# Transposing the pooled features with fp32 PE transposes instead of split-precision identity matmuls, with the semaphore waits around them reworked

A Trainium2 kernel in raw Bass, reviewed for correctness before it was run.

## The reference

~~~python
import numpy as np
import jax
import jax.numpy as jnp
def _softmax(x, axis=-1):
    return jax.nn.softmax(x, axis=axis)
def _gelu(x):
    return jax.nn.gelu(x, approximate=True)
def _silu(x):
    return jax.nn.silu(x)
def _sigmoid(x):
    return jax.nn.sigmoid(x)
def _layernorm(x, axis=-1, eps=1e-5):
    m = jnp.mean(x, axis=axis, keepdims=True)
    v = jnp.var(x, axis=axis, keepdims=True)
    return (x - m) / jnp.sqrt(v + eps)
def _scatter_add(tgt, idx, src, axis=0):
    return tgt.at[idx].add(src)
def _segment_sum(src, seg, n):
    return jax.ops.segment_sum(src, seg, n)
kernel_name = 'mk_conv_seq_d1_conv_nchw256_07e6e9'
def setup_inputs(seed: int = 0):
    np.random.seed(seed)
    _w = jnp.asarray
    def _rec_inputs():
        import jax
        import jax.numpy as jnp
        _gk = jax.random.key(seed)
        x = -0.0002422 + 1 * jax.random.normal(jax.random.fold_in(_gk, 1), (64, 256, 64, 25), jnp.float32)
        return x
    x = _rec_inputs()
    def _L0_conv_setup():
        import jax, jax.numpy as jnp
        import numpy as np
        PSP_SIZES = (1, 4, 8, 16)
        def conv1x1(x, w, b):
            return jnp.einsum('bctv,oc->botv', x, w) + b[None, :, None, None]
        def psp(feats):
            n, c, t, v = feats.shape
            f = feats.reshape(n * v, c, t)
            outs = []
            for s in PSP_SIZES:
                p = f.reshape(n * v, c, s, t // s).mean(axis=-1)
                outs.append(p.reshape(n, c, s * v))
            return jnp.concatenate(outs, axis=-1)
        key = jax.random.key(seed)
        ks = jax.random.split(key, 8)
        B, C, T, V = (64, 256, 64, 25)
        C2 = C // 2
        std = 0.02
        return {'x': jax.random.normal(ks[0], (B, C, T, V), dtype=jnp.float32), 'g_w': jax.random.normal(ks[1], (C2, C), dtype=jnp.float32) * std, 'g_b': jnp.zeros((C2,), dtype=jnp.float32), 'theta_w': jax.random.normal(ks[2], (C2, C), dtype=jnp.float32) * std, 'theta_b': jnp.zeros((C2,), dtype=jnp.float32), 'W_w': jax.random.normal(ks[3], (C, C2), dtype=jnp.float32) * std, 'W_b': jnp.zeros((C,), dtype=jnp.float32), 'bn_gamma': jnp.ones((C,), dtype=jnp.float32), 'bn_beta': jnp.zeros((C,), dtype=jnp.float32), 'bn_mean': jnp.zeros((C,), dtype=jnp.float32), 'bn_var': jnp.ones((C,), dtype=jnp.float32)}
    _L0_conv_all = _L0_conv_setup()
    _L0_conv_in = {k: v for k, v in _L0_conv_all.items() if k in ('g_w', 'g_b', 'theta_w', 'theta_b', 'W_w', 'W_b', 'bn_gamma', 'bn_beta', 'bn_mean', 'bn_var', )}
    del _L0_conv_all
    return {
        "x": x,
        "L0_conv_g_w": _L0_conv_in["g_w"],
        "L0_conv_g_b": _L0_conv_in["g_b"],
        "L0_conv_theta_w": _L0_conv_in["theta_w"],
        "L0_conv_theta_b": _L0_conv_in["theta_b"],
        "L0_conv_W_w": _L0_conv_in["W_w"],
        "L0_conv_W_b": _L0_conv_in["W_b"],
        "L0_conv_bn_gamma": _L0_conv_in["bn_gamma"],
        "L0_conv_bn_beta": _L0_conv_in["bn_beta"],
        "L0_conv_bn_mean": _L0_conv_in["bn_mean"],
        "L0_conv_bn_var": _L0_conv_in["bn_var"],
    }
def reference(x, L0_conv_g_w, L0_conv_g_b, L0_conv_theta_w, L0_conv_theta_b, L0_conv_W_w, L0_conv_W_b, L0_conv_bn_gamma, L0_conv_bn_beta, L0_conv_bn_mean, L0_conv_bn_var):
    import jax
    import jax.numpy as jnp
    def _L0_conv_ref(x, g_w, g_b, theta_w, theta_b, W_w, W_b, bn_gamma, bn_beta, bn_mean, bn_var):
        import jax, jax.numpy as jnp
        import numpy as np
        PSP_SIZES = (1, 4, 8, 16)
        def conv1x1(x, w, b):
            return jnp.einsum('bctv,oc->botv', x, w) + b[None, :, None, None]
        def psp(feats):
            n, c, t, v = feats.shape
            f = feats.reshape(n * v, c, t)
            outs = []
            for s in PSP_SIZES:
                p = f.reshape(n * v, c, s, t // s).mean(axis=-1)
                outs.append(p.reshape(n, c, s * v))
            return jnp.concatenate(outs, axis=-1)
        B, C, T, V = x.shape
        C2 = C // 2
        eps = 1e-05
        g_x = psp(conv1x1(x, g_w, g_b))
        phi = g_x
        g_perm = jnp.swapaxes(g_x, 1, 2)
        theta = conv1x1(x, theta_w, theta_b).reshape(B, C2, T * V)
        theta = jnp.swapaxes(theta, 1, 2)
        f = jnp.einsum('bnc,bcs->bns', theta, phi)
        f = jax.nn.softmax(f, axis=-2)
        y = jnp.einsum('bns,bsc->bnc', f, g_perm)
        y = jax.nn.softmax(y, axis=-2)
        y = jnp.swapaxes(y, 1, 2).reshape(B, C2, T, V)
        y = conv1x1(y, W_w, W_b)
        z = y + x
        inv = jax.lax.rsqrt(bn_var + eps)
        z = (z - bn_mean[None, :, None, None]) * (inv * bn_gamma)[None, :, None, None] + bn_beta[None, :, None, None]
        return jax.nn.relu(z)
    def _gn(v, G=32, eps=1e-5):
        B_, C_, H_, W_ = v.shape
        g = v.reshape(B_, G, C_ // G, H_, W_)
        m = jnp.mean(g, axis=(2, 3, 4), keepdims=True)
        s = jnp.var(g, axis=(2, 3, 4), keepdims=True)
        return ((g - m) / jnp.sqrt(s + eps)).reshape(v.shape)
    def _ln_c(v, eps=1e-6):
        m = jnp.mean(v, axis=1, keepdims=True)
        s = jnp.var(v, axis=1, keepdims=True)
        return (v - m) / jnp.sqrt(s + eps)
    def _ln_t(v, eps=1e-5):
        m = jnp.mean(v, axis=-1, keepdims=True)
        s = jnp.var(v, axis=-1, keepdims=True)
        return (v - m) / jnp.sqrt(s + eps)
    def _to_tokens(v):
        B_, C_, H_, W_ = v.shape
        return v.reshape(B_, C_, H_ * W_).transpose(0, 2, 1)
    def _from_tokens(t, like):
        B_, C_, H_, W_ = like.shape
        return t.transpose(0, 2, 1).reshape(B_, C_, H_, W_)
    x = _L0_conv_ref(x, L0_conv_g_w, L0_conv_g_b, L0_conv_theta_w, L0_conv_theta_b, L0_conv_W_w, L0_conv_W_b, L0_conv_bn_gamma, L0_conv_bn_beta, L0_conv_bn_mean, L0_conv_bn_var)
    return x
_drawn_inputs = setup_inputs
def setup_inputs(seed=0):
    import zlib
    import numpy as np
    out = dict(_drawn_inputs(seed))
    spreads = {'L0_conv_g_b': (0.0, 0.8),
     'L0_conv_theta_b': (0.0, 0.1),
     'L0_conv_W_b': (0.0, 0.1),
     'L0_conv_bn_gamma': (1.0, 0.2),
     'L0_conv_bn_beta': (0.0, 0.1),
     'L0_conv_bn_mean': (0.0, 0.1),
     'L0_conv_bn_var': (1.0, 0.2)}
    factors = {'L0_conv_g_w': 8.0, 'L0_conv_theta_w': 8.0, 'L0_conv_W_w': 8.0}
    for name, (base, spread) in spreads.items():
        noise = np.random.default_rng([zlib.crc32(name.encode()), seed]).standard_normal(out[name].shape)
        drawn = base * np.exp(spread * noise) if base else spread * noise
        out[name] = jnp.asarray(drawn.astype(out[name].dtype))
    for name, factor in factors.items():
        out[name] = (out[name] * factor).astype(out[name].dtype)
    return out
~~~

## The kernel before

This version passed the check below.

~~~python
from contextlib import ExitStack
import concourse.bass as bass
from concourse import mybir
F32 = mybir.dt.float32
F32R = mybir.dt.float32r
ALU = mybir.AluOpType
ACT = mybir.ActivationFunctionType
AX = mybir.AxisListType
P = 128
POOLS = (1, 4, 8, 16)
BN_EPS = 1e-5
XHALVES = 7
def psp_nonlocal_kernel(nc, x, g_wT, g_b, theta_wT, theta_b, W_wT, bn_params, out):
    B, C, T, V = x.shape
    C2 = g_wT.shape[1]
    N = T * V
    CH = C // P
    assert C == CH * P and C2 == P and CH == 2
    NC = 4
    CW = N // NC
    S = V * sum(POOLS)
    ST = -(-S // P)
    SR = -(-S // ST)
    SP = ST * SR
    GT = 2
    GC = ST // GT
    GROUPS = NC * GC
    SLOTS = 4
    DVE_GROUPS = (4, 7, 10)
    EARLY = 4
    BANK = 512
    assert CW <= BANK and N == NC * CW and ST == GC * GT and GROUPS % SLOTS == 0
    level_at, at = {}, 0
    for s in POOLS:
        level_at[s] = (at, at + V * s)
        at += V * s
    COARSE = level_at[POOLS[-1]][0]
    FINE = V * POOLS[-1]
    WINDOW = T // POOLS[-1]
    assert WINDOW == 4
    PYRAMID = [FINE >> i for i in range(1, POOLS[-1].bit_length())]
    ctx = ExitStack()
    with ctx:
        def sb(name, shape, dt=F32):
            return ctx.enter_context(nc.sbuf_tensor(name, shape, dt))
        def sem(name):
            return ctx.enter_context(nc.semaphore(name))
        x_ring = sb("x_ring", [P, XHALVES, N])
        pair_sums = sb("pair_sums", [P, CH, N // 2])
        quad_sums = sb("quad_sums", [P, CH, FINE])
        phi = sb("phi", [P, SP])
        phi_sums = sb("phi_sums", [P, COARSE])
        sums_8 = sb("sums_8", [P, PYRAMID[2]])
        mean_scale = sb("mean_scale", [P, COARSE])
        phi_hi = sb("phi_hi", [P, 2, SP], F32R)
        phi_lo = sb("phi_lo", [P, 2, SP], F32R)
        theta_hi = sb("theta_hi", [P, N], F32R)
        theta_lo = sb("theta_lo", [P, N], F32R)
        gT = sb("gT", [P, 2, ST * P])
        gT_hi = sb("gT_hi", [P, ST * P], F32R)
        gT_lo = sb("gT_lo", [P, ST * P], F32R)
        probs = sb("probs", [P, 2, ST, N])
        probs_hi = sb("probs_hi", [P, SLOTS, GT, CW], F32R)
        probs_lo = sb("probs_lo", [P, SLOTS, GT, CW], F32R)
        neg_max = sb("neg_max", [P, ST])
        half_max = sb("half_max", [P, 2])
        zhalf = sb("zhalf", [P, 2, ST])
        zsum = sb("zsum", [P, ST])
        zinv = sb("zinv", [P, ST])
        y_sb = sb("y_sb", [P, N])
        ychunk_max = sb("ychunk_max", [P, NC])
        yneg_max = sb("yneg_max", [P, 1])
        yzsum = sb("yzsum", [P, 1])
        yzinv = sb("yzinv", [P, 1])
        gw_sb = sb("gw_sb", [P, CH, C2])
        tw_sb = sb("tw_sb", [P, CH, C2])
        Ww_sb = sb("Ww_sb", [P, C])
        Ww_hi = sb("Ww_hi", [P, C], F32R)
        Ww_lo = sb("Ww_lo", [P, C], F32R)
        gb_sb = sb("gb_sb", [P, 1])
        tb_sb = sb("tb_sb", [P, 1])
        bn = sb("bn", [P, 5, CH])
        bn_exp = sb("bn_exp", [P, CH])
        bn_inv = sb("bn_inv", [P, CH])
        bn_a = sb("bn_a", [P, CH])
        bn_c = sb("bn_c", [P, CH])
        ident = sb("ident", [P, P])
        ident_r = sb("ident_r", [P, P], F32R)
        f_ps = ctx.enter_context(nc.psum_tensor("f_ps", [P, NC, BANK], F32))
        pair_a = ctx.enter_context(nc.psum_tensor("pair_a", [P, 2, BANK], F32))
        pair_b = ctx.enter_context(nc.psum_tensor("pair_b", [P, 2, BANK], F32))
        f_front, f_back = f_ps[:, 0:2, :], f_ps[:, 2:4, :]
        theta_ps = (pair_b, pair_a)
        g_ps = pair_a
        y_ps = pair_b
        out_ps = (pair_b, f_front, pair_b, pair_a)
        TPB = ST // 2
        assert ST % 2 == 0 and TPB * P <= BANK and FINE <= BANK and COARSE <= BANK
        x_landed = [[sem(f"x_landed_{parity}_{h}") for h in range(CH)] for parity in ("even", "odd")]
        weights_landed = sem("weights_landed")
        ident_made = sem("ident_made")
        bn_step = sem("bn_step")
        consts_ready = sem("consts_ready")
        pads_cleared = sem("pads_cleared")
        pool_step = sem("pool_step")
        pair_upper_ready = sem("pair_upper_ready")
        quads_ready = sem("quads_ready")
        phi_fine_ready = sem("phi_fine_ready")
        phi_ready = sem("phi_ready")
        g_ready = sem("g_ready")
        phi_hi_ready = sem("phi_hi_ready")
        phi_lo_ready = sem("phi_lo_ready")
        gT_ready = sem("gT_ready")
        gT_saved = sem("gT_saved")
        theta_ready = sem("theta_ready")
        theta_hi_ready = sem("theta_hi_ready")
        theta_lo_ready = sem("theta_lo_ready")
        f_ready = sem("f_ready")
        halves_ready = sem("halves_ready")
        max_ready = sem("max_ready")
        probs_ready = sem("probs_ready")
        zsum_ready = sem("zsum_ready")
        zinv_ready = sem("zinv_ready")
        gT_hi_step = sem("gT_hi_step")
        gT_parts_ready = sem("gT_parts_ready")
        group_hi_ready = sem("group_hi_ready")
        group_lo_ready = sem("group_lo_ready")
        group_lo_ready_dve = sem("group_lo_ready_dve")
        group_used = sem("group_used")
        y_saved = sem("y_saved")
        ymax_ready = sem("ymax_ready")
        yexp_ready = sem("yexp_ready")
        yzinv_ready = sem("yzinv_ready")
        y_hi_ready = sem("y_hi_ready")
        y_lo_ready = sem("y_lo_ready")
        W_hi_ready = sem("W_hi_ready")
        W_parts_ready = sem("W_parts_ready")
        o_ready = sem("o_ready")
        res_added = sem("res_added")
        relu_done = sem("relu_done")
        stored = [sem("stored_lower"), sem("stored_upper")]
        x_dram = x.rearrange("b (h p) t v -> b p h (t v)", p=P)
        out_dram = out.rearrange("b (h p) t v -> b h p (t v)", p=P)
        def x_half(b, h):
            return x_ring[:, bass.ds((CH * b + h) % XHALVES, 1), :].rearrange("p o n -> p (o n)")
        def chunk(c, n=1):
            return slice(c * CW, (c + n) * CW)
        def tile(t):
            return slice(t * SR, (t + 1) * SR)
        def group_of(g, parity):
            t = GT * (g % GC)
            return probs[0:SR, parity, t:t + GT, chunk(g // GC)]
        Y_SLOT = [SLOTS - 2, SLOTS - 1]
        assert GT == 2
        WEIGHT_DMAS = 6
        LAST = B - 1
        block = ctx.enter_context(nc.Block())
        @block.sync
        def _(sp):
            BACK = [-(-(XHALVES - h) // CH) for h in range(CH)]
            FREES = [(h - XHALVES) % CH for h in range(CH)]
            def load_x(b, h, parity):
                if type(b) is not int or b >= BACK[h]:
                    sp.wait_ge(stored[FREES[h]], 16 * (b - BACK[h] + 1))
                sp.dma_start(x_half(b, h), x_dram[b, :, h]).then_inc(x_landed[parity][h], 16)
            def store(b, h):
                sp.wait_ge(relu_done, 4 * b + 2 * h + 2)
                sp.dma_start(out_dram[b, h], x_half(b, h)).then_inc(stored[h], 16)
            for b in range(2):
                for h in range(CH):
                    load_x(b, h, b)
            for h in range(CH):
                sp.wait_ge(x_landed[0][h], 16)
                load_x(2, h, 0)
            sp.wait_ge(x_landed[1][0], 16)
            load_x(3, 0, 1)
            def store_and_load(p, parity):
                store(p - 1, 0)
                load_x(p + 2, 1, parity)
                store(p - 1, 1)
                load_x(p + 3, 0, 1 - parity)
            with sp.Fori(1, LAST - 3, 2) as p:
                store_and_load(p, 1)
                store_and_load(p + 1, 0)
            store(LAST - 3, 0)
            load_x(LAST, 1, LAST % 2)
            store(LAST - 3, 1)
            for b in (LAST - 2, LAST - 1, LAST):
                for h in range(CH):
                    store(b, h)
            for h in range(CH):
                sp.wait_ge(stored[h], 16 * B)
        @block.gpsimd
        def _(pool):
            nc.gpsimd.memset(ident[:], 0.0).then_inc(pool_step, 1)
            nc.gpsimd.memset(bn_exp[:], -0.5).then_inc(pool_step, 1)
            for s in POOLS[:-1]:
                last = nc.gpsimd.memset(mean_scale[:, level_at[s][0]:level_at[s][1]], float(s) / POOLS[-1])
            last.then_inc(pool_step, 1)
            pool.wait_ge(pool_step, 3)
            nc.gpsimd.affine_select(out=ident[:], in_=ident[:], compare_op=ALU.not_equal, fill=1.0, base=0,
                                    pattern=[[-1, P]], channel_multiplier=1).then_inc(ident_made, 1)
            pool.wait_ge(bn_step, 1)
            nc.gpsimd.tensor_tensor(bn_inv[:], bn_inv[:], bn_exp[:], ALU.pow).then_inc(bn_step, 1)
            SETUP_STEPS = 3
            HALVINGS = len(PYRAMID)
            STEPS = 1 + HALVINGS
            def pair_lower(b, parity, turn):
                pool.wait_ge(x_landed[parity][0], 16 * turn)
                if type(b) is not int or b > 0:
                    pool.wait_ge(quads_ready, b)
                src = x_half(b, 0)
                nc.gpsimd.tensor_tensor(pair_sums[:, 0, :], src[:, 0::2], src[:, 1::2],
                                        ALU.add).then_inc(pool_step, 1)
            def quads(b):
                if type(b) is not int or b > 0:
                    pool.wait_ge(g_ready, b)
                pool.wait_ge(pool_step, SETUP_STEPS + STEPS * b + 1)
                pool.wait_ge(pair_upper_ready, b + 1)
                nc.gpsimd.tensor_tensor(quad_sums[:], pair_sums[:, :, 0::2], pair_sums[:, :, 1::2],
                                        ALU.add).then_inc(quads_ready, 1)
            def coarse_phi(b):
                pool.wait_ge(phi_fine_ready, b + 1)
                def sums(s):
                    return phi_sums[:, level_at[s][0]:level_at[s][1]]
                src = phi[:, COARSE:S]
                for i, dst in enumerate((sums(8), sums(4), sums_8[:], sums(1))):
                    if i > 0:
                        pool.wait_ge(pool_step, SETUP_STEPS + STEPS * b + i + 1)
                    nc.gpsimd.tensor_tensor(dst, src[:, 0::2], src[:, 1::2], ALU.add).then_inc(pool_step, 1)
                    src = dst
                pool.wait_ge(pool_step, SETUP_STEPS + STEPS * (b + 1))
                nc.gpsimd.tensor_tensor(phi[:, 0:COARSE], phi_sums[:], mean_scale[:],
                                        ALU.mult).then_inc(phi_ready, 1)
            def save_phi_lo(b, parity):
                pool.wait_ge(phi_hi_ready, b + 1)
                nc.gpsimd.tensor_tensor(phi_lo[:, parity, :], phi[:], phi_hi[:, parity, :].bitcast(F32),
                                        ALU.subtract).then_inc(phi_lo_ready, 1)
            def group_lo(b, g, parity):
                if g in DVE_GROUPS:
                    return
                pool.wait_ge(group_hi_ready, GROUPS * b + g + 1)
                nc.gpsimd.tensor_tensor(probs_lo[0:SR, g % SLOTS], group_of(g, parity),
                                        probs_hi[0:SR, g % SLOTS].bitcast(F32),
                                        ALU.subtract).then_inc(group_lo_ready, 1)
            def phase(p, parity, turn, with_last=True, with_next=True):
                for g in range(SLOTS, GROUPS):
                    if with_last:
                        group_lo(p - 1, g, 1 - parity)
                if with_next:
                    pair_lower(p + 1, 1 - parity, turn)
                    quads(p + 1)
                    coarse_phi(p + 1)
                    save_phi_lo(p + 1, 1 - parity)
                for g in range(SLOTS):
                    group_lo(p, g, parity)
            pair_lower(0, 0, 1)
            quads(0)
            coarse_phi(0)
            save_phi_lo(0, 0)
            phase(0, 0, 1, with_last=False)
            with pool.Fori(1, LAST, 2) as p:
                phase(p, 1, (p + 1) // 2 + 1)
                phase(p + 1, 0, (p + 1) // 2 + 1)
            phase(LAST, LAST % 2, 0, with_next=False)
            for g in range(SLOTS, GROUPS):
                group_lo(LAST, g, LAST % 2)
        @block.tensor
        def _(pe):
            def make_g(b):
                pe.wait_ge(quads_ready, b + 1)
                for h in range(CH):
                    mm = nc.tensor.matmul(g_ps[:, 0, 0:FINE], gw_sb[:, h, :], quad_sums[:, h, :],
                                          start=(h == 0), stop=(h == CH - 1))
                mm.then_inc(g_ready, 1)
            def transpose_phi(b, parity):
                pe.wait_ge(phi_hi_ready, b + 1)
                pe.wait_ge(phi_lo_ready, b + 1)
                for t in range(ST):
                    dst = f_back[0:SR, t // TPB, (t % TPB) * P:(t % TPB + 1) * P]
                    nc.tensor.matmul(dst, phi_hi[:, parity, tile(t)], ident_r[:], start=True, stop=False)
                    mm = nc.tensor.matmul(dst, phi_lo[:, parity, tile(t)], ident_r[:], start=False, stop=True)
                mm.then_inc(gT_ready, 1)
            def make_theta(b, pair):
                for c in range(2):
                    for h in range(CH):
                        cols = x_half(b, h)[:, chunk(2 * pair + c)]
                        mm = nc.tensor.matmul(theta_ps[pair][:, c, 0:CW], tw_sb[:, h, :], cols,
                                              start=(h == 0), stop=(h == CH - 1))
                mm.then_inc(theta_ready, 1)
            def scores(b, t, parity):
                for c in range(NC):
                    if t > 0 and c % 2 == 0:
                        pe.wait_ge(probs_ready, 2 * (ST * b + t - 1) + c // 2 + 1)
                    if t == 0 and c == 0 and (type(b) is not int or b > 1):
                        pe.wait_ge(res_added, 4 * (b - 2) + 2)
                    if t == 0 and c == 2:
                        pe.wait_ge(gT_saved, b + 1)
                    if t == 0 and c % 2 == 0:
                        pe.wait_ge(theta_hi_ready, 2 * b + c // 2 + 1)
                        pe.wait_ge(theta_lo_ready, 2 * b + c // 2 + 1)
                    dst = f_ps[0:SR, c, 0:CW]
                    hi, lo = phi_hi[:, parity, tile(t)], phi_lo[:, parity, tile(t)]
                    nc.tensor.matmul(dst, hi, theta_hi[:, chunk(c)], start=True, stop=False)
                    nc.tensor.matmul(dst, hi, theta_lo[:, chunk(c)], start=False, stop=False)
                    mm = nc.tensor.matmul(dst, lo, theta_hi[:, chunk(c)], start=False, stop=True)
                    if c % 2 == 1:
                        mm.then_inc(f_ready, 1)
            def make_y(b, c):
                if c == 0:
                    pe.wait_ge(gT_parts_ready, b + 1)
                    if type(b) is not int or b > 0:
                        pe.wait_ge(res_added, 4 * b - 1)
                if c >= 2:
                    pe.wait_ge(y_saved, 4 * b + c - 1)
                for q in range(GC):
                    g = GC * c + q
                    pe.wait_ge(group_hi_ready, GROUPS * b + g + 1)
                    if g in DVE_GROUPS:
                        pe.wait_ge(group_lo_ready_dve, len(DVE_GROUPS) * b + DVE_GROUPS.index(g) + 1)
                    else:
                        before = sum(q < g for q in range(GROUPS) if q not in DVE_GROUPS)
                        pe.wait_ge(group_lo_ready, (GROUPS - len(DVE_GROUPS)) * b + before + 1)
                    for i in range(GT):
                        t = GT * q + i
                        dst = y_ps[:, c % 2, 0:CW]
                        hi, lo = gT_hi[0:SR, t * P:(t + 1) * P], gT_lo[0:SR, t * P:(t + 1) * P]
                        p_hi, p_lo = probs_hi[0:SR, g % SLOTS, i], probs_lo[0:SR, g % SLOTS, i]
                        nc.tensor.matmul(dst, hi, p_hi, start=(t == 0), stop=False)
                        nc.tensor.matmul(dst, lo, p_hi, start=False, stop=False)
                        mm = nc.tensor.matmul(dst, hi, p_lo, start=False, stop=(t == ST - 1))
                    mm.then_inc(group_used, 1)
            def make_out(b, k):
                h, pair = k // 2, k % 2
                if k < 2:
                    pe.wait_ge(y_hi_ready, 2 * b + pair + 1)
                    pe.wait_ge(y_lo_ready, 2 * b + pair + 1)
                hi, lo = Ww_hi[:, h * P:(h + 1) * P], Ww_lo[:, h * P:(h + 1) * P]
                for c in range(2):
                    dst = out_ps[k][:, c, 0:CW]
                    y_hi, y_lo = probs_hi[:, Y_SLOT[pair], c], probs_lo[:, Y_SLOT[pair], c]
                    nc.tensor.matmul(dst, hi, y_hi, start=True, stop=False)
                    nc.tensor.matmul(dst, lo, y_hi, start=False, stop=False)
                    mm = nc.tensor.matmul(dst, hi, y_lo, start=False, stop=True)
                mm.then_inc(o_ready, 1)
            def end_of_phase(p, parity, with_last, with_next):
                if with_next:
                    pe.wait_ge(phi_fine_ready, p + 2)
                    make_theta(p + 1, 1)
                if with_last:
                    pe.wait_ge(W_parts_ready, p)
                    if with_next:
                        pe.wait_ge(theta_hi_ready, 2 * (p + 1) + 1)
                        pe.wait_ge(theta_lo_ready, 2 * (p + 1) + 1)
                    make_out(p - 1, 0)
                has_batch = type(p) is not int or 0 <= p < B
                if with_last:
                    if has_batch:
                        pe.wait_ge(probs_ready, 2 * ST * (p + 1) - 1)
                    make_out(p - 1, 1)
                if has_batch:
                    pe.wait_ge(probs_ready, 2 * ST * (p + 1))
                if with_next:
                    transpose_phi(p + 1, 1 - parity)
                if with_last:
                    pe.wait_ge(res_added, 4 * (p - 1) + 1)
                    make_out(p - 1, 2)
                    if with_next:
                        pe.wait_ge(theta_hi_ready, 2 * (p + 1) + 2)
                        pe.wait_ge(theta_lo_ready, 2 * (p + 1) + 2)
                    make_out(p - 1, 3)
            def phase(p, parity, turn=0, with_last=True, with_next=True):
                for t in range(ST):
                    scores(p, t, parity)
                    if with_last and t < NC:
                        make_y(p - 1, t)
                    if with_next and t == NC:
                        for h in range(CH):
                            pe.wait_ge(x_landed[1 - parity][h], 16 * turn)
                        if with_last:
                            pe.wait_ge(y_saved, 4 * p)
                        make_theta(p + 1, 0)
                        if type(p) is not int or p > 1:
                            pe.wait_ge(res_added, 4 * (p - 1))
                        make_g(p + 1)
                end_of_phase(p, parity, with_last, with_next)
            pe.wait_ge(consts_ready, 3)
            for h in range(CH):
                pe.wait_ge(x_landed[0][h], 16)
            make_theta(0, 0)
            make_g(0)
            end_of_phase(-1, 1, False, True)
            phase(0, 0, 1, with_last=False)
            phase(1, 1, 2)
            phase(2, 0, 2)
            with pe.Fori(3, LAST, 2) as p:
                phase(p, 1, (p + 1) // 2 + 1)
                phase(p + 1, 0, (p + 1) // 2 + 1)
            phase(LAST, LAST % 2, with_next=False)
            for c in range(NC):
                make_y(LAST, c)
            pe.wait_ge(y_saved, 4 * B)
            end_of_phase(B, 0, True, False)
        @block.scalar
        def _(act):
            act.dma_start(gw_sb[:], g_wT.rearrange("(h p) o -> p h o", p=P)).then_inc(weights_landed, 16)
            act.dma_start(tw_sb[:], theta_wT.rearrange("(h p) o -> p h o", p=P)).then_inc(weights_landed, 16)
            act.dma_start(Ww_sb[:], W_wT).then_inc(weights_landed, 16)
            act.dma_start(gb_sb[:], g_b.rearrange("(p o) -> p o", o=1)).then_inc(weights_landed, 16)
            act.dma_start(tb_sb[:], theta_b.rearrange("(p o) -> p o", o=1)).then_inc(weights_landed, 16)
            act.dma_start(bn[:], bn_params).then_inc(weights_landed, 16)
            act.wait_ge(weights_landed, 16 * WEIGHT_DMAS)
            nc.scalar.mul(gw_sb[:], gw_sb[:], 1.0 / WINDOW).then_inc(consts_ready, 1)
            act.wait_ge(ident_made, 1)
            nc.scalar.copy(ident_r[:], ident[:]).then_inc(consts_ready, 1)
            def save_phi_fine(b):
                act.wait_ge(g_ready, b + 1)
                if type(b) is not int or b > 0:
                    act.wait_ge(phi_lo_ready, b)
                nc.scalar.activation(phi[:, COARSE:S], g_ps[:, 0, 0:FINE], ACT.Identity,
                                     bias=gb_sb[:, 0:1]).then_inc(phi_fine_ready, 1)
            def save_phi_hi(b, parity):
                act.wait_ge(phi_ready, b + 1)
                nc.scalar.copy(phi_hi[:, parity, :], phi[:]).then_inc(phi_hi_ready, 1)
            def save_gT(b, parity):
                act.wait_ge(gT_ready, b + 1)
                nc.scalar.copy(gT[0:SR, parity, :].rearrange("p (a n) -> p a n", a=2),
                               f_back[0:SR, :, 0:TPB * P]).then_inc(gT_saved, 1)
            def save_theta_hi(b, pair):
                act.wait_ge(theta_ready, 2 * b + pair + 1)
                nc.scalar.activation(theta_hi[:, chunk(2 * pair, 2)].rearrange("p (c n) -> p c n", c=2),
                                     theta_ps[pair][:, :, 0:CW], ACT.Identity,
                                     bias=tb_sb[:, 0:1]).then_inc(theta_hi_ready, 1)
            def exponentials(b, t, parity):
                act.wait_ge(max_ready, ST * b + t + 1)
                for half in range(2):
                    nc.scalar.activation(
                        probs[0:SR, parity, t, chunk(2 * half, 2)].rearrange("p (c n) -> p c n", c=2),
                        f_ps[0:SR, 2 * half:2 * half + 2, 0:CW], ACT.Exp, bias=neg_max[0:SR, t:t + 1],
                        accum_out=zhalf[0:SR, half, t:t + 1]).then_inc(probs_ready, 1)
            def group_hi(b, g, parity):
                if g < SLOTS:
                    act.wait_ge(probs_ready, 2 * ST * (b + 1))
                    if g in Y_SLOT and (type(b) is not int or b > 0):
                        act.wait_ge(o_ready, 4 * (b - 1) + 3 + Y_SLOT.index(g))
                else:
                    act.wait_ge(group_used, GROUPS * b + g - SLOTS + 1)
                nc.scalar.copy(probs_hi[0:SR, g % SLOTS], group_of(g, parity)).then_inc(group_hi_ready, 1)
            def y_exponentials(b):
                act.wait_ge(ymax_ready, b + 1)
                nc.scalar.activation(y_sb[:], y_sb[:], ACT.Exp, bias=yneg_max[:, 0:1],
                                     accum_out=yzsum[:, 0:1]).then_inc(yexp_ready, 1)
            def y_hi(b, pair):
                act.wait_ge(yexp_ready, b + 1)
                nc.scalar.copy(probs_hi[:, Y_SLOT[pair]],
                               y_sb[:, chunk(2 * pair, 2)].rearrange("p (c n) -> p c n", c=2)
                               ).then_inc(y_hi_ready, 1)
            def relu(b, k):
                h, pair = k // 2, k % 2
                act.wait_ge(res_added, 4 * b + k + 1)
                cols = x_half(b, h)[:, chunk(2 * pair, 2)]
                nc.scalar.activation(cols, cols, ACT.Relu, bias=bn_c[:, h:h + 1],
                                     scale=bn_a[:, h:h + 1]).then_inc(relu_done, 1)
            def groups_hi(b, groups, parity):
                for g in groups:
                    group_hi(b, g, parity)
            def phase(p, parity, with_last=True, with_next=True):
                if with_last:
                    group_hi(p - 1, 10, 1 - parity)
                exponentials(p, 2, parity)
                if with_last:
                    groups_hi(p - 1, range(11, GROUPS), 1 - parity)
                exponentials(p, 3, parity)
                if with_last:
                    y_exponentials(p - 1)
                    y_hi(p - 1, 0)
                exponentials(p, 4, parity)
                if with_last:
                    y_hi(p - 1, 1)
                if with_next:
                    save_phi_fine(p + 1)
                    act.wait_ge(f_ready, 2 * ST * (p + 1))
                    save_theta_hi(p + 1, 0)
                    save_phi_hi(p + 1, 1 - parity)
                exponentials(p, 5, parity)
                if with_next:
                    save_theta_hi(p + 1, 1)
                groups_hi(p, range(2), parity)
                if with_next:
                    save_gT(p + 1, 1 - parity)
                if with_last:
                    relu(p - 1, 0)
                    relu(p - 1, 1)
                groups_hi(p, range(2, 5), parity)
                if with_next:
                    exponentials(p + 1, 0, 1 - parity)
                group_hi(p, 5, parity)
                if with_last:
                    relu(p - 1, 2)
                groups_hi(p, range(6, 8), parity)
                if with_next:
                    exponentials(p + 1, 1, 1 - parity)
                groups_hi(p, range(8, 10), parity)
                if with_last:
                    relu(p - 1, 3)
            save_theta_hi(0, 0)
            save_phi_fine(0)
            save_theta_hi(0, 1)
            if SP > S:
                act.wait_ge(pads_cleared, 1)
            save_phi_hi(0, 0)
            save_gT(0, 0)
            exponentials(0, 0, 0)
            exponentials(0, 1, 0)
            phase(0, 0, with_last=False)
            act.wait_ge(consts_ready, 3)
            with act.Fori(1, LAST, 2) as p:
                phase(p, 1)
                phase(p + 1, 0)
            phase(LAST, LAST % 2, with_next=False)
            groups_hi(LAST, range(10, GROUPS), LAST % 2)
            y_exponentials(LAST)
            for pair in range(2):
                y_hi(LAST, pair)
            for k in range(4):
                relu(LAST, k)
        @block.vector
        def _(dve):
            if SP > S:
                nc.vector.memset(phi[:, S:SP], 0.0).then_inc(pads_cleared, 1)
            dve.wait_ge(weights_landed, 16 * WEIGHT_DMAS)
            nc.vector.tensor_scalar(bn_inv[:], bn[:, 4, :], BN_EPS, None, ALU.add).then_inc(bn_step, 1)
            dve.wait_ge(bn_step, 2)
            nc.vector.tensor_tensor(bn_a[:], bn_inv[:], bn[:, 1, :], ALU.mult).then_inc(bn_step, 1)
            nc.vector.tensor_tensor(bn_c[:], bn[:, 0, :], bn[:, 3, :], ALU.subtract).then_inc(bn_step, 1)
            dve.wait_ge(bn_step, 4)
            nc.vector.tensor_tensor(bn_c[:], bn_c[:], bn_a[:], ALU.mult).then_inc(bn_step, 1)
            dve.wait_ge(bn_step, 5)
            nc.vector.tensor_tensor(bn_c[:], bn_c[:], bn[:, 2, :], ALU.add).then_inc(consts_ready, 1)
            def low_part(dst, psum, bias, hi):
                return nc.vector.scalar_tensor_tensor(out=dst, in0=psum, scalar=bias, in1=hi,
                                                      op0=ALU.add, op1=ALU.subtract)
            def save_theta_lo(b, pair):
                dve.wait_ge(theta_hi_ready, 2 * b + pair + 1)
                low_part(theta_lo[:, chunk(2 * pair, 2)].rearrange("p (c n) -> p c n", c=2),
                         theta_ps[pair][:, :, 0:CW], tb_sb[:, 0:1],
                         theta_hi[:, chunk(2 * pair, 2)].bitcast(F32).rearrange("p (c n) -> p c n", c=2)
                         ).then_inc(theta_lo_ready, 1)
            def maxima(b, t):
                for half in range(2):
                    dve.wait_ge(f_ready, 2 * (ST * b + t) + half + 1)
                    nc.vector.tensor_reduce(half_max[0:SR, half:half + 1],
                                            f_ps[0:SR, 2 * half:2 * half + 2, 0:CW], AX.XY, ALU.max,
                                            negate=True).then_inc(halves_ready, 1)
                dve.wait_ge(halves_ready, 2 * (ST * b + t + 1))
                nc.vector.tensor_tensor(neg_max[0:SR, t:t + 1], half_max[0:SR, 0:1], half_max[0:SR, 1:2],
                                        ALU.min).then_inc(max_ready, 1)
            def save_y(b, c):
                if c == 0 and (type(b) is not int or b > 0):
                    dve.wait_ge(y_lo_ready, 2 * b)
                dve.wait_ge(group_used, GROUPS * b + GC * (c + 1))
                nc.vector.tensor_scalar(y_sb[:, chunk(c)], y_ps[:, c % 2, 0:CW], 1.0, None, ALU.mult,
                                        ALU.max, accum_out=ychunk_max[:, c:c + 1]).then_inc(y_saved, 1)
            def y_maximum(b):
                dve.wait_ge(y_saved, 4 * b + 4)
                nc.vector.tensor_reduce(yneg_max[:, 0:1], ychunk_max[:], AX.X, ALU.max,
                                        negate=True).then_inc(ymax_ready, 1)
            def scale_W(b):
                dve.wait_ge(yexp_ready, b + 1)
                nc.vector.reciprocal(yzinv[:, 0:1], yzsum[:, 0:1]).then_inc(yzinv_ready, 1)
                dve.wait_ge(yzinv_ready, b + 1)
                nc.vector.tensor_scalar(Ww_hi[:], Ww_sb[:], yzinv[:, 0:1], None,
                                        ALU.mult).then_inc(W_hi_ready, 1)
                dve.wait_ge(W_hi_ready, b + 1)
                nc.vector.scalar_tensor_tensor(out=Ww_lo[:], in0=Ww_sb[:], scalar=yzinv[:, 0:1],
                                               in1=Ww_hi[:].bitcast(F32), op0=ALU.mult,
                                               op1=ALU.subtract).then_inc(W_parts_ready, 1)
            def y_lo(b, pair):
                dve.wait_ge(y_hi_ready, 2 * b + pair + 1)
                nc.vector.tensor_tensor(probs_lo[:, Y_SLOT[pair]],
                                        y_sb[:, chunk(2 * pair, 2)].rearrange("p (c n) -> p c n", c=2),
                                        probs_hi[:, Y_SLOT[pair]].bitcast(F32),
                                        ALU.subtract).then_inc(y_lo_ready, 1)
            LOTS = (range(EARLY), range(EARLY, ST))
            def sum_halves(b, lot):
                tiles = LOTS[lot]
                dve.wait_ge(probs_ready, 2 * (ST * b + tiles[-1] + 1))
                span = slice(tiles[0], tiles[-1] + 1)
                nc.vector.tensor_tensor(zsum[0:SR, span], zhalf[0:SR, 0, span], zhalf[0:SR, 1, span],
                                        ALU.add).then_inc(zsum_ready, 1)
            def invert_sums(b, lot):
                span = slice(LOTS[lot][0], LOTS[lot][-1] + 1)
                dve.wait_ge(zsum_ready, 2 * b + lot + 1)
                nc.vector.reciprocal(zinv[0:SR, span], zsum[0:SR, span]).then_inc(zinv_ready, 1)
            def scale_gT_hi(b, parity, lot):
                dve.wait_ge(gT_saved, b + 1)
                dve.wait_ge(zinv_ready, 2 * b + lot + 1)
                for t in LOTS[lot]:
                    cols = slice(t * P, (t + 1) * P)
                    last = nc.vector.tensor_scalar(gT_hi[0:SR, cols], gT[0:SR, parity, cols],
                                                   zinv[0:SR, t:t + 1], None, ALU.mult)
                last.then_inc(gT_hi_step, 1)
            def scale_gT_lo(b, parity, lot):
                dve.wait_ge(gT_hi_step, 2 * b + lot + 1)
                for t in LOTS[lot]:
                    cols = slice(t * P, (t + 1) * P)
                    last = nc.vector.scalar_tensor_tensor(out=gT_lo[0:SR, cols], in0=gT[0:SR, parity, cols],
                                                          scalar=zinv[0:SR, t:t + 1],
                                                          in1=gT_hi[0:SR, cols].bitcast(F32),
                                                          op0=ALU.mult, op1=ALU.subtract)
                if lot == 1:
                    last.then_inc(gT_parts_ready, 1)
            def residual(b, k):
                h, pair = k // 2, k % 2
                dve.wait_ge(o_ready, 4 * b + k + 1)
                cols = x_half(b, h)[:, chunk(2 * pair, 2)].rearrange("p (c n) -> p c n", c=2)
                nc.vector.tensor_tensor(cols, out_ps[k][:, :, 0:CW], cols, ALU.add).then_inc(res_added, 1)
            def group_lo(b, g, parity):
                dve.wait_ge(group_hi_ready, GROUPS * b + g + 1)
                nc.vector.tensor_tensor(probs_lo[0:SR, g % SLOTS], group_of(g, parity),
                                        probs_hi[0:SR, g % SLOTS].bitcast(F32),
                                        ALU.subtract).then_inc(group_lo_ready_dve, 1)
            def pair_upper(b, parity, turn):
                dve.wait_ge(x_landed[parity][1], 16 * turn)
                if type(b) is not int or b > 0:
                    dve.wait_ge(quads_ready, b)
                src = x_half(b, 1)
                nc.vector.tensor_tensor(pair_sums[:, 1, :], src[:, 0::2], src[:, 1::2],
                                        ALU.add).then_inc(pair_upper_ready, 1)
            def phase(p, parity, turn=0, with_last=True, with_next=True):
                for t in range(ST):
                    if with_last and t == NC:
                        save_y(p - 1, NC - 1)
                        y_maximum(p - 1)
                    maxima(p, t)
                    if with_last and 1 <= t < NC:
                        save_y(p - 1, t - 1)
                    if with_last and t < len(DVE_GROUPS):
                        group_lo(p - 1, DVE_GROUPS[t], 1 - parity)
                    if with_next and t == 2:
                        pair_upper(p + 1, 1 - parity, turn)
                    if t == NC:
                        if with_last:
                            y_lo(p - 1, 0)
                            scale_W(p - 1)
                        sum_halves(p, 0)
                        invert_sums(p, 0)
                        scale_gT_hi(p, parity, 0)
                if with_next:
                    save_theta_lo(p + 1, 0)
                if with_last:
                    y_lo(p - 1, 1)
                scale_gT_lo(p, parity, 0)
                if with_last:
                    residual(p - 1, 0)
                sum_halves(p, 1)
                if with_next:
                    save_theta_lo(p + 1, 1)
                invert_sums(p, 1)
                if with_last:
                    residual(p - 1, 1)
                scale_gT_hi(p, parity, 1)
                if with_last:
                    residual(p - 1, 2)
                scale_gT_lo(p, parity, 1)
                if with_last:
                    residual(p - 1, 3)
            pair_upper(0, 0, 1)
            save_theta_lo(0, 0)
            save_theta_lo(0, 1)
            phase(0, 0, 1, with_last=False)
            with dve.Fori(1, LAST, 2) as p:
                phase(p, 1, (p + 1) // 2 + 1)
                phase(p + 1, 0, (p + 1) // 2 + 1)
            phase(LAST, LAST % 2, with_next=False)
            for c in range(NC):
                if c < len(DVE_GROUPS):
                    group_lo(LAST, DVE_GROUPS[c], LAST % 2)
                save_y(LAST, c)
            y_maximum(LAST)
            scale_W(LAST)
            for pair in range(2):
                y_lo(LAST, pair)
            for k in range(4):
                residual(LAST, k)
_BN_PARAMS = ("W_b", "bn_gamma", "bn_beta", "bn_mean", "bn_var")
def kernel(**inputs):
    import numpy as _np
    import concourse.bacc as _bacc
    from concourse import mybir as _mybir
    from concourse.bass_utils import run_bass_kernel_spmd as _run
    nc = _bacc.Bacc("TRN2", target_bir_lowering=False, num_devices=1)
    arrays = {"x": _np.ascontiguousarray(inputs["x"])}
    for name in ("g_w", "theta_w", "W_w"):
        arrays[name + "T"] = _np.ascontiguousarray(_np.asarray(inputs["L0_conv_" + name]).T)
    for name in ("g_b", "theta_b"):
        arrays[name] = _np.ascontiguousarray(inputs["L0_conv_" + name])
    stacked = _np.stack([_np.asarray(inputs["L0_conv_" + name]) for name in _BN_PARAMS])
    arrays["bn_params"] = _np.ascontiguousarray(stacked.reshape(len(_BN_PARAMS), -1, P).transpose(2, 0, 1))
    aps = {n: nc.dram_tensor("in_" + n, a.shape, _mybir.dt.from_np(a.dtype), kind="ExternalInput").ap()
           for n, a in arrays.items()}
    out = nc.dram_tensor("out", arrays["x"].shape, _mybir.dt.float32, kind="ExternalOutput").ap()
    psp_nonlocal_kernel(nc, aps["x"], aps["g_wT"], aps["g_b"], aps["theta_wT"], aps["theta_b"], aps["W_wT"],
                        aps["bn_params"], out)
    r = _run(nc, [{"in_" + n: a for n, a in arrays.items()}], core_ids=[0])
    return r.results[0]["out"]
~~~

## The change

The transposed copy of `phi` that feeds the second attention product was built from twelve float32r matmuls of `phi_hi` and `phi_lo` against a rounded identity. This version transposes the fp32 `phi` directly with six `nc.tensor.transpose` calls, so the transposed values are exact and the work can start as soon as `phi` is complete. The rounded identity `ident_r` and its setup copy go away. The tensor engine now waits on `phi_ready`, `ident_made` and `pads_cleared`, and `save_phi_fine` waits for the previous transpose before it overwrites `phi`.

~~~diff
--- before.py
+++ after.py
@@ -84,9 +84,8 @@
         bn_inv = sb("bn_inv", [P, CH])
         bn_a = sb("bn_a", [P, CH])
         bn_c = sb("bn_c", [P, CH])
         ident = sb("ident", [P, P])
-        ident_r = sb("ident_r", [P, P], F32R)
         f_ps = ctx.enter_context(nc.psum_tensor("f_ps", [P, NC, BANK], F32))
         pair_a = ctx.enter_context(nc.psum_tensor("pair_a", [P, 2, BANK], F32))
         pair_b = ctx.enter_context(nc.psum_tensor("pair_b", [P, 2, BANK], F32))
         f_front, f_back = f_ps[:, 0:2, :], f_ps[:, 2:4, :]
@@ -272,15 +271,13 @@
                 for h in range(CH):
                     mm = nc.tensor.matmul(g_ps[:, 0, 0:FINE], gw_sb[:, h, :], quad_sums[:, h, :],
                                           start=(h == 0), stop=(h == CH - 1))
                 mm.then_inc(g_ready, 1)
-            def transpose_phi(b, parity):
-                pe.wait_ge(phi_hi_ready, b + 1)
-                pe.wait_ge(phi_lo_ready, b + 1)
+            def transpose_phi(b):
+                pe.wait_ge(phi_ready, b + 1)
                 for t in range(ST):
                     dst = f_back[0:SR, t // TPB, (t % TPB) * P:(t % TPB + 1) * P]
-                    nc.tensor.matmul(dst, phi_hi[:, parity, tile(t)], ident_r[:], start=True, stop=False)
-                    mm = nc.tensor.matmul(dst, phi_lo[:, parity, tile(t)], ident_r[:], start=False, stop=True)
+                    mm = nc.tensor.transpose(dst, phi[:, tile(t)], ident[:])
                 mm.then_inc(gT_ready, 1)
             def make_theta(b, pair):
                 for c in range(2):
                     for h in range(CH):
@@ -360,9 +357,9 @@
                     make_out(p - 1, 1)
                 if has_batch:
                     pe.wait_ge(probs_ready, 2 * ST * (p + 1))
                 if with_next:
-                    transpose_phi(p + 1, 1 - parity)
+                    transpose_phi(p + 1)
                 if with_last:
                     pe.wait_ge(res_added, 4 * (p - 1) + 1)
                     make_out(p - 1, 2)
                     if with_next:
@@ -383,9 +380,12 @@
                         if type(p) is not int or p > 1:
                             pe.wait_ge(res_added, 4 * (p - 1))
                         make_g(p + 1)
                 end_of_phase(p, parity, with_last, with_next)
-            pe.wait_ge(consts_ready, 3)
+            pe.wait_ge(consts_ready, 2)
+            pe.wait_ge(ident_made, 1)
+            if SP > S:
+                pe.wait_ge(pads_cleared, 1)
             for h in range(CH):
                 pe.wait_ge(x_landed[0][h], 16)
             make_theta(0, 0)
             make_g(0)
@@ -410,14 +410,13 @@
             act.dma_start(tb_sb[:], theta_b.rearrange("(p o) -> p o", o=1)).then_inc(weights_landed, 16)
             act.dma_start(bn[:], bn_params).then_inc(weights_landed, 16)
             act.wait_ge(weights_landed, 16 * WEIGHT_DMAS)
             nc.scalar.mul(gw_sb[:], gw_sb[:], 1.0 / WINDOW).then_inc(consts_ready, 1)
-            act.wait_ge(ident_made, 1)
-            nc.scalar.copy(ident_r[:], ident[:]).then_inc(consts_ready, 1)
             def save_phi_fine(b):
                 act.wait_ge(g_ready, b + 1)
                 if type(b) is not int or b > 0:
                     act.wait_ge(phi_lo_ready, b)
+                    act.wait_ge(gT_ready, b)
                 nc.scalar.activation(phi[:, COARSE:S], g_ps[:, 0, 0:FINE], ACT.Identity,
                                      bias=gb_sb[:, 0:1]).then_inc(phi_fine_ready, 1)
             def save_phi_hi(b, parity):
                 act.wait_ge(phi_ready, b + 1)
@@ -512,9 +511,9 @@
             save_gT(0, 0)
             exponentials(0, 0, 0)
             exponentials(0, 1, 0)
             phase(0, 0, with_last=False)
-            act.wait_ge(consts_ready, 3)
+            act.wait_ge(consts_ready, 2)
             with act.Fori(1, LAST, 2) as p:
                 phase(p, 1)
                 phase(p + 1, 0)
             phase(LAST, LAST % 2, with_next=False)
~~~

## The check

The check is the build for the chip, then a run in the instruction-level simulator with its race detector on. The run must end, and the outputs must be finite and agree with the reference within bounds. The ways it can end:

A. it passes
B. a data race: two accesses to the same memory (SBUF, PSUM or DRAM) that nothing orders, a PSUM bank conflict among them
C. a semaphore race: a wait that different increments can meet, or an increment or clear that is not ordered with a wait and can change what the wait sees
D. deadlock or hang: instructions wait on each other for ever, whether the build finds the cycle, the simulator stops, or the run times out
E. NaN or inf turns up in an output or on the way
F. wrong values: finite, but they differ from the reference by more than the check allows
G. a read of memory that was never written or still holds another tile's data, or an access out of bounds
H. the build refuses the kernel: no space, an operand or instruction that the hardware rules do not allow, or a check of the builder such as low-precision accumulation
I. the chip stops the program with an error

## The review, before the run

**phi_hi and phi_lo, read by `scores` (highest risk).** ACT writes `phi_hi` in `save_phi_hi`. Pool writes `phi_lo` in `save_phi_lo`. PE reads both in `scores`, which has no wait on `phi_hi_ready` or `phi_lo_ready` of its own.

Before the change, PE's only waits on them were the two at the head of `transpose_phi`. They guarded the scores as well, because `scores(b, 0)` follows the transpose in PE order. The change replaces both with `pe.wait_ge(phi_ready, b + 1)`. Pool raises `phi_ready` at the end of `coarse_phi`, before either half exists.

Remaining orderings for batch 0:
- `scores(0, 0)` at c=0 waits only for `theta_hi_ready` 1 and `theta_lo_ready` 1.
- ACT's order is `save_theta_hi(0, 0)`, `save_phi_fine(0)`, `save_theta_hi(0, 1)`, then `save_phi_hi(0, 0)`. A theta count of 1 therefore says nothing about `phi_hi`.
- `gT_saved` orders `phi_hi`, but it is waited on only at c=2. Chunks 0 and 1 read `phi_hi` unordered.
- Nothing on the ACT or DVE paths that PE waits for up to `scores(0, 4)` follows Pool's `save_phi_lo(0, 0)`. The first PE wait that does is `quads_ready` 2 in `make_g(1)`, after `scores(0, 4)`. Tiles 0 to 4 read `phi_lo` unordered.

Later batches:
- `phi_hi` is ordered from b=1 on. PE waits for `probs_ready` at `2 * ST * b`, and that last increment comes from `exponentials(b - 1, 5)`, after `save_phi_hi(b)` on ACT.
- `phi_lo` tile 0 stays unordered in every batch. The first Pool increment after `save_phi_lo(b)` that PE awaits is `group_lo_ready` in `make_y(b - 1, 0)`, which is issued after `scores(b, 0)`.

Timing does not close this at start-up. After `phi_ready`, `phi_hi` needs an ACT copy of 726 elements, about 0.8 µs. Pool's subtraction follows; at roughly 2.5 cycles per two-input element (the Trainium skill, GPSIMD Engine Reference) it adds about 1.5 µs. PE has only six transposes and two matmuls before it reads `phi_lo`, so the two are close. Even if the write happens to land first, no semaphore orders them, and the race detector should report it. If the read lands first, it also meets unwritten NaN bytes.

**phi reuse: safe.** PE is a new reader of `phi`. `act.wait_ge(gT_ready, b)` covers `save_phi_fine(b)`. Pool's coarse write follows through `phi_fine_ready`. This adds no cycle: transpose b-1 finishes before phase b-1 begins on PE.

**Transpose inputs: safe.** `phi_ready` b+1 covers the coarse part directly and the fine part through Pool's wait on `phi_fine_ready`. S=725 and SP=726, so the pad column exists, and PE now waits for `pads_cleared`. `ident_made` covers `ident`.

**consts_ready: safe.** Two increments remain, ACT's `gw_sb` scaling and DVE's final `bn_c`. Both waits now ask for 2, so both increments are required.

**Shapes and PSUM: safe.** The input is [128, 121], the identity [128, 128] and the output [121, 128] in fp32. Three tiles take 384 columns of each bank. An fp32 transpose keeps its dtype, and these do not accumulate, so clearing a bank's written bits does no harm.

**f_back: safe.** The `probs_ready` wait at `2 * ST * (p + 1)` precedes the transposes, and `gT_saved` precedes the scores in those banks.

**WAR on phi_hi and phi_lo: safe.** `act.wait_ge(f_ready, 2 * ST * (p + 1))` precedes `save_phi_hi(p + 1)`, and Pool follows through `phi_hi_ready`.

**Numerics: safe.** The direct fp32 transpose is at least as accurate as the hi and lo sum.

The least trusted place is `transpose_phi`, where the two removed waits also carried the operands of `scores`. The repair is to wait for `phi_hi_ready` and `phi_lo_ready` at b+1 before the first score matmul of each batch.

A 4%, B 82%, C 1%, D 1%, E 4%, F 2%, G 4%, H 2%, I 0%.

Forecast: B.

## The result

The version read memory that it had not written, or went out of bounds.

~~~text
RuntimeError: Attempt to read data for sbuf tensor phi_hi (id: 13) accessed memory that's uninitialized
~~~

## The repair

A later version passed the same check. Against the failing version:

~~~diff
--- before.py
+++ after.py
@@ -291,6 +291,9 @@
                         pe.wait_ge(probs_ready, 2 * (ST * b + t - 1) + c // 2 + 1)
                     if t == 0 and c == 0 and (type(b) is not int or b > 1):
                         pe.wait_ge(res_added, 4 * (b - 2) + 2)
+                    if t == 0 and c == 0:
+                        pe.wait_ge(phi_hi_ready, b + 1)
+                        pe.wait_ge(phi_lo_ready, b + 1)
                     if t == 0 and c == 2:
                         pe.wait_ge(gT_saved, b + 1)
                     if t == 0 and c % 2 == 0:
~~~

## Why

The fault is in `transpose_phi`. The change removed `pe.wait_ge(phi_hi_ready, b + 1)` and `pe.wait_ge(phi_lo_ready, b + 1)` and put `pe.wait_ge(phi_ready, b + 1)` in their place. The new wait is right for the transposes, which now read `phi`. The removed pair had a second use: `scores` reads `phi_hi` and `phi_lo`, has no wait on either, and follows the transposes in PE order.

Order of events for batch 0:

1. Pool ends `coarse_phi(0)` and raises `phi_ready` to 1. This releases two engines. ACT may start the copy in `save_phi_hi(0, 0)`, and PE may start the six transposes.
2. PE finishes `end_of_phase(-1, 1, False, True)`. Neither `probs_ready` wait applies there, because `has_batch` is false for -1.
3. PE enters `scores(0, 0, 0)`. At t=0 and c=0 the `probs_ready` and `res_added` waits are skipped. Only `theta_hi_ready` 1 and `theta_lo_ready` 1 remain. ACT raises the first before `save_phi_fine(0)`, and DVE raises the second on the strength of the first. Neither implies `phi_hi`.
4. PE issues `nc.tensor.matmul(dst, hi, theta_hi[:, chunk(c)], start=True, stop=False)` while the ACT copy has not landed. The simulator finds `phi_hi` never written and stops.

The reader can be pinned to that matmul. Pool's `save_phi_lo` also reads `phi_hi`, but it waits for `phi_hi_ready`. Chunks 2 and 3 of tile 0 come after the `gT_saved` wait, and ACT raises that after `save_phi_hi`. Chunk 1 reads the same tile as chunk 0, so chunk 0 meets the unwritten bytes first. PE first reads the other parity slot in `scores(1, 0, 1)`. That read comes after PE's wait for `probs_ready` at 2 * ST, whose last increment comes from `exponentials(0, 5, 0)`, after `save_phi_hi(1, 1)` on ACT.

The repair puts both waits into `scores` at t == 0 and c == 0, ahead of the first score matmul of every batch. Each copy covers the whole `[P, SP]` slot of its parity, so one wait covers all six tiles, and the later tiles follow in PE order. This is a cure: the consumer now waits on the producers' own semaphores. The transposes still wait for `phi_ready` and not for the two halves, so the change keeps that earlier wait.

The `phi_hi_ready` line answers the printed message. The `phi_lo_ready` line closes the same gap one step further on, which the failing run did not reach. Since Pool waits for `phi_hi_ready` before it writes `phi_lo`, the `phi_lo_ready` line alone would order both (not run).

The repair leaves alone the `gT_ready` wait in `save_phi_fine`, the new `ident_made` and `pads_cleared` waits, the `consts_ready` count of 2 and the transposes themselves. The passing run clears them as they stand.

The evidence does not settle by how much PE was early. It does not show whether `phi_lo` would have been read unwritten in batch 0 or 1, or stale from batch 2 on, where its slot holds data from two batches before. Whether the race detector would have reported the pair, had the copy landed first, is also not run.

## On a chip

It would be a real hazard on a chip: no semaphore holds PE back from the first `phi_hi` reads of batch 0 or from the first-tile `phi_lo` reads of any batch, so an early read would take whatever bytes lie there and give wrong scores with no error raised. This rests on the code and on the Trainium skill's "Trainium Architecture — The Big Picture", which states that engines run in parallel and synchronise only through semaphores. No chip run shows whether PE would arrive early there.

## The review in hindsight

The review named the cause and the repair, but chose another letter. It found that the two removed waits "guarded the scores as well" and that chunks 0 and 1 "read `phi_hi` unordered". The deciding step was listing the waits left ahead of `scores(0, 0)` and asking what each one implies.

The letter went wrong in the timing paragraph. It gave `phi_hi` about 0.8 µs for the ACT copy, then weighed only `phi_lo` against PE: "PE has only six transposes and two matmuls before it reads `phi_lo`, so the two are close." The matmul order in `scores` reads `hi` first, two matmuls before `lo`. So the first contest was six transposes against the ACT copy, both waiting on the same `phi_ready`, and that contest was never worked out.

The review did write that an early read "also meets unwritten NaN bytes", yet gave G 4% against 82% for B. Batch 0 is the first use of the slot. An unordered read there that comes early can be stopped as a read of unwritten memory before any race is reported.

## What to carry to other kernels

Before removing or changing a wait, list every later instruction on that engine that reads what the wait covered, not only the instructions beside it. When a consumer is moved to an earlier source, give each remaining reader of the old source its own wait at its first use. An unordered read of a buffer on its first trip can show up as uninitialised memory rather than as a race, so work out which read comes first and what the buffer holds then.
